# A change to a kernel

A Trainium2 kernel in Tile for eight cores. Each change is traced through the code before it is run; then its result is given, and at the end why.

## The inputs

From the reference program:

~~~python
kernel_name = 'mk_seq_preln_d1_jaxref_r4_509993'
~~~

The reference program's inputs, by name, type and shape, before any split over the cores:

~~~text
L0_attn_x: bfloat16 [4, 1024, 256]
L0_attn_qkv_w: bfloat16 [768, 256]
L0_attn_qkv_b: bfloat16 [768]
L0_attn_proj_w: bfloat16 [256, 256]
L0_attn_proj_b: bfloat16 [256]
L0_ffn_centroids: bfloat16 [8, 256]
L0_ffn_ln_g: bfloat16 [8, 256]
L0_ffn_ln_b: bfloat16 [8, 256]
L0_ffn_w1: bfloat16 [8, 1024, 256]
L0_ffn_b1: bfloat16 [8, 1024]
L0_ffn_w2: bfloat16 [8, 256, 1024]
L0_ffn_b2: bfloat16 [8, 256]
~~~

## The kernel

This version passes the check below. Parts that the changes do not touch are left out, as marked.

~~~python
import contextlib
import numpy as np
import concourse.bass as bass
import concourse.tile as tile
from concourse import mybir
from concourse.kernels.custom_comms.mesh import tile_mesh_allgather_device
from concourse.libnrt import PhysicalAddress, get_dma_mask_from_physical, logical_to_physical_core_id
BF = mybir.dt.bfloat16
F32 = mybir.dt.float32
I16 = mybir.dt.int16
I32 = mybir.dt.int32
ACTF = mybir.ActivationFunctionType
OP = mybir.AluOpType
AX = mybir.AxisListType
P = 128
D = 256
H = 16
S = 1024
Q = 512
E = 8
F = 1024
C = 64
WCOLS = 4360
GROUPS = [list(range(8))]
EPS = 1e-5
SLACK = 0.35
AFILL = 0.5
OVER = 0.5
SAFE = 4 * (70 / 72) ** 2
OVN = C + 0.5
SHARD = ("core_a", "core_b", "hbm")
def input_shard_spec():
    return {
        "L0_attn_x": (("core_a", "core_b"), None, None),
        "L0_ffn_w1": (SHARD, None, None),
        "L0_ffn_w2": (SHARD, None, None),
        "L0_ffn_b1": (SHARD, None),
        "L0_ffn_b2": (SHARD, None),
        "L0_ffn_ln_g": (SHARD, None),
        "L0_ffn_ln_b": (SHARD, None),
    }
def _tables():
    import ml_dtypes
    bf = ml_dtypes.bfloat16
    half = 8
    freqs = 1.0 / 10000.0 ** (np.arange(half, dtype=np.float64) / half)
    pos = np.arange(S, dtype=np.float64)
    ang = pos[:, None] * freqs[None, :]
    row = np.zeros((32, S))
    row[0:8] = np.cos(ang).T
    row[8:16] = np.cos(ang).T
    row[16:24] = np.sin(ang).T
    row[24:32] = np.sin(ang).T
    csk = np.tile(row, (4, 1))
    r = np.arange(P)[:, None]
    c = np.arange(64)[None, :]
    capq = np.stack([
        np.concatenate([np.where(r <= 2 * c + p, 1.0, 0.0), csk[:, p::2], 2.0 * r + p], axis=1) for p in range(2)
    ])
    perm = np.zeros((P, 256))
    for h in range(8):
        for r_ in range(16):
            perm[h * 16 + r_, h * 32 + r_] = 1.0
        for r_ in range(8):
            perm[h * 16 + 8 + r_, h * 32 + 16 + r_] = -1.0
            perm[h * 16 + r_, h * 32 + 24 + r_] = 1.0
    ident = np.eye(P)
    dup = np.zeros((P, P))
    lsel = np.zeros((P, 4))
    for j in range(4):
        lsel[32 * j + 16, j] = 1.0
        for r_ in range(32):
            dup[32 * j + r_ % 16, 32 * j + r_] = 1.0
            dup[32 * j + 16 + r_ % 16, 32 * j + r_] = 1.0
    upper = (np.arange(P)[:, None] < np.arange(P)[None, :]).astype(np.float64)
    row0 = np.zeros((P, P))
    row0[0] = 1.0
    off = np.tile(256.0 * np.arange(E), (P, 2))
    hm = (np.arange(P)[:, None] // 32 == np.arange(16)[None, :] % 4).astype(np.float64)
    ioe = np.tile(8.0 - np.arange(E), (P, 2))
    consta = np.concatenate([ident, perm, dup], axis=1).astype(bf)
    constb = np.concatenate([upper, np.ones((P, P)), row0, lsel, off, ioe, hm], axis=1).astype(bf)
    slots = np.tile((np.arange(E)[:, None] * 256 + np.arange(C)[None, :]).reshape(1, -1), (P, 1)).astype(np.int16)
    return dict(csk=csk.astype(bf), capq=capq.astype(bf), consta=consta, constb=constb, slots=slots)
def kernel(tc: tile.TileContext, ins: dict, outs: list) -> None:
    nc = tc.nc
    out = outs[0]
    T = {k: nc.inline_tensor(v, name="tab_" + k) for k, v in _tables().items()}
    par = nc.sync.snap(nc.sync.partition_id() % 2, min_val=0, max_val=1)
    parq = nc.tensor.snap(nc.tensor.partition_id() % 2, min_val=0, max_val=1)
    x = ins["L0_attn_x"]
    qkv_w = ins["L0_attn_qkv_w"]
    with contextlib.ExitStack() as es:
        cp = es.enter_context(tc.sbuf_pool(name="const", bufs=1))
        wk = es.enter_context(tc.sbuf_pool(name="work", bufs=2))
        pp = es.enter_context(tc.sbuf_pool(name="pexp", bufs=4))
        psS = es.enter_context(tc.psum_pool(name="psS", bufs=2))
        psO = es.enter_context(tc.psum_pool(name="psO", bufs=1))
        psM = es.enter_context(tc.psum_pool(name="psM", bufs=3))
        def sb(shape, dt, name, pool=cp, **kw):
            kw.setdefault("tag", name)
            return pool.tile(shape, dt, name=name, **kw)
        def M(shape=(P, 512), dt=F32):
            return psM.tile(list(shape), dt, name="M")
        warm = sb([P, 1], F32, "warm")
        nc.vector.memset(warm[:], 0.0)
        zero = sb([P, P], BF, "zero")
        nc.vector.memset(zero[:], 0.0)
        mhalf = sb([P, 4], F32, "mhalf")
        nc.vector.memset(mhalf[:], -0.5)
        xk = sb([P, 8, D], BF, "xk")
        xv = x[0].rearrange("(t p) d -> p t d", p=P)
        nc.sync.dma_start(out=xk[:, 0:4, :], in_=xv[:, 0:4, :])
        wq = sb([P, 6, D], BF, "wq")
        wqv = qkv_w.rearrange("(t p) d -> p t d", p=P)
        nc.scalar.dma_start(out=wq[:, 0:4, :], in_=wqv[:, 0:4, :])
        ca = sb([P, 512], BF, "ca")
        nc.sync.dma_start(out=ca[:], in_=T["consta"][:, :])
        ident, perm, dup = ca[:, 0:128], ca[:, 128:384], ca[:, 384:512]
        bq = sb([6, P], BF, "bq")
        nc.sync.dma_start(out=bq[:], in_=ins["L0_attn_qkv_b"].rearrange("(t p) -> t p", p=P))
        w1n = sb([P, 8, D], BF, "w1n")
        nc.scalar.dma_start(out=w1n[:], in_=ins["L0_ffn_w1"][0].rearrange("(t p) d -> p t d", p=P))
        gb = sb([2, D], BF, "gb")
        nc.sync.dma_start(out=gb[0:1, :], in_=ins["L0_ffn_ln_g"][:, :])
        nc.sync.dma_start(out=gb[1:2, :], in_=ins["L0_ffn_ln_b"][:, :])
        b1o = sb([8, P], BF, "b1o")
        nc.sync.dma_start(out=b1o[:], in_=ins["L0_ffn_b1"][0].rearrange("(t p) -> t p", p=P))
        csk = sb([P, S], BF, "csk")
        nc.sync.dma_start(out=csk[:, 0:512], in_=T["csk"][:, 0:512])
        capq = sb([P, 64 + Q + 1], BF, "capq")
        nc.sync.dma_start(out=capq[:], in_=T["capq"][bass.ds(par, 1)].rearrange("o p c -> p (o c)"))
        cap, csq = capq[:, 0:64], capq[:, 64:64 + Q]
        nc.sync.dma_start(out=wq[:, 4:6, :], in_=wqv[:, 4:6, :])
        vb = sb([P, D], BF, "vb")
        nc.sync.dma_start(out=vb[:], in_=ins["L0_attn_qkv_b"][512:768].partition_broadcast(P))
        nc.sync.dma_start(out=xk[:, 4:8, :], in_=xv[:, 4:8, :])
        w2n = sb([P, 2, F], BF, "w2n")
        nc.sync.dma_start(out=w2n[:], in_=ins["L0_ffn_w2"][0].rearrange("(t p) d -> p t d", p=P))
        nc.sync.dma_start(out=csk[:, 512:1024], in_=T["csk"][:, 512:1024])
        b2o = sb([P, D], BF, "b2o")
        nc.sync.dma_start(out=b2o[:], in_=ins["L0_ffn_b2"][0].partition_broadcast(P))
        cb = sb([P, 436], BF, "cb")
        nc.sync.dma_start(out=cb[:], in_=T["constb"][:, :])
        upper, ones, row0 = cb[:, 0:128], cb[:, 128:256], cb[:, 256:384]
        lsel, off, ioe = cb[:, 384:388], cb[:, 388:404], cb[:, 404:420]
        pw = sb([P, 2, D], BF, "pw")
        nc.sync.dma_start(out=pw[:], in_=ins["L0_attn_proj_w"].rearrange("(t p) d -> p t d", p=P))
        cen = sb([E, D], BF, "cen")
        nc.sync.dma_start(out=cen[:], in_=ins["L0_ffn_centroids"][:, :])
        xq = sb([P, 4, D], BF, "xq")
        nc.sync.dma_start(
            out=xq[:].unsqueeze(2),
            in_=x[0].rearrange("(t p two) d -> p t two d", t=4, p=P, two=2)[:, :, bass.ds(par, 1), :],
        )
        pb = sb([P, D], BF, "pb")
# ... lines 157 to 205 left out
        EN = mybir.EngineType
        def keep(n):
            ps = M()
            for _ in range(n):
                nc.tensor.matmul(out=ps[:], lhsT=zero[:, 0:P], rhs=zero[:, 0:1].to_broadcast([P, 512]), start=True, stop=True)
        def A(kind, shape):
            pool = {"S": psS, "O": psO, "M": psM}[kind]
            return pool.tile(list(shape), F32, name=kind)
        def ln_stats(hf):
            for t in range(4 * hf, 4 * hf + 4):
                st = wk.tile([P, 6], F32, name="st")
                nc.vector.bn_stats(out=st[:], in_=xk[:, t, :])
                nc.vector.bn_aggr(out=mv[:, t, :], in_=st[:])
            r = sb([P, 4], F32, "l1_%d" % hf)
            nc.vector.tensor_scalar(out=r[:], in0=mv[:, 4 * hf:4 * hf + 4, 1], scalar1=EPS, scalar2=None, op0=OP.add)
            nc.gpsimd.tensor_tensor(out=r[:], in0=r[:], in1=mhalf[:], op=OP.pow)
            lnr[hf] = r
        lnr = {}
        def ln_xh(hf):
            r = lnr[hf]
            for tt in range(4):
                t = 4 * hf + tt
                nc.vector.tensor_scalar(out=xh[:, t, :], in0=xk[:, t, :], scalar1=mv[:, t, 0:1],
                                        scalar2=r[:, tt:tt + 1], op0=OP.subtract, op1=OP.mult)
        def ln_T(hf, d):
            ps = M((P, 512), BF)
            for tt in range(4):
                nc.tensor.transpose(out=ps[:, tt * P:(tt + 1) * P], in_=xh[:, 4 * hf + tt, d * P:(d + 1) * P],
                                    identity=ident)
            if d == 1 and hf == 0:
                nc.scalar.copy(out=xT[:, d, hf * 512:(hf + 1) * 512], in_=ps[:])
            else:
                nc.vector.tensor_copy(out=xT[:, d, hf * 512:(hf + 1) * 512], in_=ps[:])
        def qkw(qk):
            ps2 = psS.tile([P, 2, 512], F32, name="S")
            for d in range(2):
                for rt in range(2):
                    nc.tensor.matmul(out=ps2[:, d, rt * 256:(rt + 1) * 256],
                                     lhsT=wq[:, 2 * qk + rt, d * P:(d + 1) * P], rhs=perm, start=True, stop=True)
            nc.scalar.copy(out=wT[:, :, qk, :], in_=ps2[:])
        def qkbias():
            ps = M((P, 6), BF)
            nc.tensor.transpose(out=ps[:], in_=bq[:], identity=ident[0:6, 0:6])
            nc.vector.tensor_copy(out=bT[:], in_=ps[:])
            ps = M((P, 8))
            for qk in range(2):
                for g in range(4):
                    nc.tensor.matmul(out=ps[:, qk * 4 + g:qk * 4 + g + 1], lhsT=perm[:, (g % 2) * P:(g % 2 + 1) * P],
                                     rhs=bT[:, 2 * qk + g // 2:2 * qk + g // 2 + 1], start=True, stop=True)
            nc.vector.tensor_copy(out=bias[:].rearrange("p a b -> p (a b)"), in_=ps[:])
        qtmp = {}
        def do_k(hf, g):
            ps = M()
            for d in range(2):
                nc.tensor.matmul(out=ps[:], lhsT=wT[:, d, 1, g * P:(g + 1) * P],
                                 rhs=xT[:, d, hf * 512:(hf + 1) * 512], start=(d == 0), stop=(d == 1))
            nc.vector.scalar_tensor_tensor(out=k32[:, g, hf * 512:(hf + 1) * 512], in0=ps[:],
                                           scalar=bias[:, 1, g:g + 1], in1=csk[:, hf * 512:(hf + 1) * 512],
                                           op0=OP.add, op1=OP.mult)
        def do_q(hf, g):
            ps = M((P, 2, 256))
            for d in range(2):
                nc.tensor.matmul(out=ps[:, 0, :], lhsT=wT[:, d, 0, g * P:(g + 1) * P],
                                 rhs=xT[:, d, hf * 512:(hf + 1) * 512][:, bass.ds(parq, 256, 2)],
                                 start=(d == 0), stop=(d == 1))
            qt = wk.tile([P, 256], BF, name="qt")
            nc.vector.scalar_tensor_tensor(out=qt[:], in0=ps[:, 0, :], scalar=bias[:, 0, g:g + 1],
                                           in1=csq[:, hf * 256:(hf + 1) * 256], op0=OP.add, op1=OP.mult)
            qtmp[hf, g] = (ps, qt)
        def do_qdup(hf, g):
            ps, qt = qtmp.pop((hf, g))
            nc.tensor.matmul(out=ps[:, 1, :], lhsT=dup, rhs=qt[:], start=True, stop=True)
            if hf == 0 and g >= 2:
                nc.scalar.copy(out=q32[:, g, hf * 256:(hf + 1) * 256], in_=ps[:, 1, :])
            else:
                nc.vector.tensor_copy(out=q32[:, g, hf * 256:(hf + 1) * 256], in_=ps[:, 1, :])
            if hf == 1:
                for j in range(4):
                    eng = nc.vector if j < 2 else nc.gpsimd
                    r = slice(32 * j, 32 * j + 32)
                    eng.tensor_copy(out=q32m[g // 2][r, g % 2, j, :], in_=q32[r, g, 256:512])
        def wv():
            ps = M((P, 2, D), BF)
            for d in range(2):
                for rt in range(2):
                    nc.tensor.transpose(out=ps[:, d, rt * P:(rt + 1) * P], in_=wq[:, 4 + rt, d * P:(d + 1) * P],
                                        identity=ident)
            nc.scalar.copy(out=wvT[:], in_=ps[:])
        def do_v(k2):
            ps = M((P, 2, D))
            for i in range(2):
                kt = 2 * k2 + i
                for d in range(2):
                    nc.tensor.matmul(out=ps[:, i, :], lhsT=xT[:, d, kt * P:(kt + 1) * P], rhs=wvT[:, d, :],
                                     start=(d == 0), stop=(d == 1))
            nc.vector.tensor_tensor(out=v32[:, 2 * k2:2 * k2 + 2, :, 0:16],
                                    in0=ps[:].rearrange("p i (h r) -> p i h r", r=16),
                                    in1=vb[:].rearrange("p (h r) -> p h r", r=16).unsqueeze(1).to_broadcast(
                                        [P, 2, H, 16]), op=OP.add)
        def w_small():
            ps = M((P, 12), BF)
            for d in range(2):
                nc.tensor.transpose(out=ps[:, 2 * d:2 * d + 2], in_=gb[:, d * P:(d + 1) * P], identity=ident[0:2, 0:2])
            nc.tensor.transpose(out=ps[:, 4:12], in_=b1o[:], identity=ident[0:8, 0:8])
            nc.vector.tensor_copy(out=gbT[:].rearrange("p a b -> p (a b)"), in_=ps[:, 0:4])
            nc.vector.tensor_copy(out=lnbT[:], in_=ps[:, 0:4].rearrange("p (a b) -> p a b", b=2)[:, :, 1])
            nc.vector.tensor_copy(out=b1T[:], in_=ps[:, 4:12])
        def do_w(i):
            ps = M((P, 8, P), BF)
            pf = ps[:].rearrange("p a b -> p (a b)")
            if i < 2:
                for ft in range(8):
                    nc.tensor.transpose(out=ps[:, ft, :], in_=w1n[:, ft, i * P:(i + 1) * P], identity=ident)
                nc.scalar.copy(out=w1r[:, i, :], in_=pf)
                nc.vector.tensor_scalar(out=mineA[:, i * 1024:(i + 1) * 1024], in0=pf, scalar1=gbT[:, i, 0:1],
                                        scalar2=None, op0=OP.mult)
            else:
                for k in range(8):
                    ft, dt = (i - 2) * 4 + k // 2, k % 2
                    nc.tensor.transpose(out=ps[:, k, :], in_=w2n[:, dt, ft * P:(ft + 1) * P], identity=ident)
                if i == 2:
                    nc.scalar.copy(out=mineB[:, (i - 2) * 1024:(i - 1) * 1024], in_=pf)
                else:
                    nc.scalar.copy(out=mineB[:, (i - 2) * 1024:(i - 1) * 1024], in_=pf)
        def w_bias_a():
            ps = M((P, 8))
            for i in range(16):
                ft, d = i // 2, i % 2
                nc.tensor.matmul(out=ps[:, ft:ft + 1], lhsT=w1r[:, d, ft * P:(ft + 1) * P], rhs=lnbT[:, d:d + 1],
                                 start=(d == 0), stop=(d == 1))
            nc.vector.tensor_tensor(out=b1p[:], in0=ps[:], in1=b1T[:], op=OP.add)
            nc.vector.tensor_scalar(out=mineB[:, 2048:2056], in0=b1p[:], scalar1=-1.0, scalar2=None, op0=OP.mult)
        def w_bias_b():
            ps = M((P, D))
            for ft in range(8):
                nc.tensor.matmul(out=ps[:], lhsT=b1p[:, ft:ft + 1].to_broadcast([P, P]),
                                 rhs=mineB[:, ft * 256:(ft + 1) * 256], start=(ft == 0), stop=(ft == 7))
            nc.vector.tensor_tensor(out=mineB[:, 2056:2312], in0=ps[:], in1=b2o[:], op=OP.add)
        ptiles = {}
        ptiles_used = []
        def widths(hf, m):
            res = []
            o = 0
            for kt in (2 * m + 1, 2 * m):
                c0 = max(0, 64 * kt - 256 * hf)
                res.append((kt, c0, 256 - c0, o))
                o += 256 - c0
            return res, o
        stiles = {}
        def do_s(u):
            with tc.high_priority():
                do_s_(u)
        def do_e(u):
            with tc.high_priority():
                do_e_(u)
        def do_s_(u):
            hf, g, m, pr = u
            res, W = widths(hf, m)
            ps = psS.tile([P, 2, 512], F32, name="S")
            if hf == 0 and u != (0, 0, 0, 0):
                nc.tensor.matmul(out=ps[:, 0, :], lhsT=zero[:, 0:P], rhs=zero[:, 0:1].to_broadcast([P, 512]),
                                 start=True, stop=True)
            for kt, c0, w, o in res:
                for jj in range(2):
                    j = 2 * pr + jj
                    if hf == 1:
                        nc.tensor.matmul(out=ps[:, jj, o:o + w], lhsT=k32[:, g, kt * P:(kt + 1) * P],
                                         rhs=q32m[g // 2][:, g % 2, j, c0:256], start=True, stop=True)
                        continue
                    nc.tensor.matmul(out=ps[:, jj, o:o + w],
                                     lhsT=k32[32 * j:32 * j + 32, g, kt * P:(kt + 1) * P],
                                     rhs=q32[32 * j:32 * j + 32, g, hf * 256 + c0:hf * 256 + 256],
                                     start=True, stop=True)
            stiles[u] = ps
        def do_e_(u):
            hf, g, m, pr = u
            res, W = widths(hf, m)
            ps = stiles.pop(u)
            if 2 * m >= 4 * hf:
                ring = ptd if hf else ptda
                pt = ring[len(ptiles_used) % len(ring)]
                ptiles_used.append(u)
                o = 64
            else:
                pt = pp.tile([P, 2, 512], BF, name="pt")
                o = 0
            nc.scalar.activation(out=pt[:, :, o:o + W], in_=ps[:, :, 0:W], func=ACTF.Exp, scale=asc[:])
            if o:
                w1 = res[0][2]
                v = pt[:, :, 64:64 + 2 * w1].rearrange("p j (b c) -> p j b c", b=2)[:, :, :, 0:64]
                eng = nc.vector if pr == 1 or (hf, g, m) == (1, 3, 3) else nc.gpsimd
                eng.tensor_tensor(out=v, in0=v,
                                  in1=cap.unsqueeze(1).unsqueeze(1).to_broadcast([P, 2, 2, 64]), op=OP.mult)
            ptiles[u] = pt
        otiles = {}
        def do_pv(hf, g, m):
            res, W = widths(hf, m)
            if m == 0:
                otiles[hf, g] = psO.tile([P, 512], F32, name="O")
            ob = otiles[hf, g]
            o_ = ob[:, 0:2 * 4 * 17].rearrange("p (q j r) -> p q j r", q=2, j=4)
            pts = [ptiles.pop((hf, g, m, pr)) for pr in range(2)]
            last = (hf, g, m) == (1, 3, 3)
            for _ in range(2 * last):
                nc.tensor.matmul(out=ob[:], lhsT=zero[:, 0:P], rhs=zero[:, 0:1].to_broadcast([P, 512]), start=False,
                                 stop=False, skip_group_check=True)
            gap = 64 if 2 * m >= 4 * hf else 0
            first = m == 0
            for j in range(4):
                for kt, c0, w, o in res:
                    for qt in range(c0 // P, 2):
                        s = gap + o + P * qt - c0
                        nc.tensor.matmul(out=o_[:, qt, j, :], lhsT=pts[j // 2][:, j % 2, s:s + P],
                                         rhs=v32[:, kt, 4 * g + j, 0:17], start=first, stop=(kt == 4 * hf + 3),
                                         skip_group_check=True)
                        first = False
            for _ in range(3 * last):
                nc.tensor.matmul(out=ob[:, 136:512], lhsT=zero[:, 0:P], rhs=zero[:, 0:1].to_broadcast([P, 376]),
                                 start=False, stop=True, skip_group_check=True)
        def norm_a(hf, g):
            o_ = otiles.pop((hf, g))[:, 0:2 * 4 * 17].rearrange("p (q j r) -> p q j r", q=2, j=4)
            rl = wk.tile([P, 2, 4], F32, name="rl")
            nc.vector.reciprocal(out=rl[:], in_=o_[:, :, :, 16])
            nc.vector.tensor_tensor(
                out=an[:, 2 * hf:2 * hf + 2, g // 2, (g % 2) * 64:(g % 2) * 64 + 64].rearrange(
                    "p q (j r) -> p q j r", r=16),
                in0=o_[:, :, :, 0:16], in1=rl[:].unsqueeze(3).to_broadcast([P, 2, 4, 16]), op=OP.mult)
        def norm_t(hf, c):
            ps = M((P, 2, P), BF)
            for i in range(2):
                nc.tensor.transpose(out=ps[:, i, :], in_=an[:, 2 * hf + i, c, :], identity=ident)
            nc.vector.tensor_copy(out=attnT[:, c, hf * 256:(hf + 1) * 256], in_=ps[:].rearrange("p a b -> p (a b)"))
        chl = sb([E, 2, D], BF, "chl")
        def prep_0():
            sm = sb([E, 1], F32, "sm")
            nc.scalar.activation(out=chl[:, 1, :], in_=cen[:], func=ACTF.Copy, accum_out=sm[:])
            nc.gpsimd.tensor_scalar(out=sm[:], in0=sm[:], scalar1=1.0 / D, scalar2=None, op0=OP.mult)
            cc_ = sb([E, D], F32, "cc_")
            nc.gpsimd.tensor_scalar(out=cc_[:], in0=cen[:], scalar1=sm[:], scalar2=None, op0=OP.subtract)
            nc.gpsimd.tensor_copy(out=chl[:, 0, :], in_=cc_[:])
            nc.gpsimd.tensor_tensor(out=chl[:, 1, :], in0=cc_[:], in1=chl[:, 0, :], op=OP.subtract)
        def prep_T(dt):
            ps = M((P, 2, P), BF)
            for c in range(2):
                nc.tensor.transpose(out=ps[:, c, :], in_=pw[:, dt, c * P:(c + 1) * P], identity=ident)
            nc.vector.tensor_copy(out=projT[:, :, dt * P:(dt + 1) * P], in_=ps[:])
        def prep_c():
            ps = M((P, 36), BF)
            for d in range(2):
                for i in range(2):
                    nc.tensor.transpose(out=ps[:, d * 16 + i * 8:d * 16 + i * 8 + 8],
                                        in_=chl[:, i, d * P:(d + 1) * P], identity=ident[0:8, 0:8])
            nc.tensor.transpose(out=ps[:, 32:34], in_=pbr[:], identity=ident[0:2, 0:2])
            nc.vector.tensor_copy(out=cT[:].rearrange("p a b -> p (a b)"), in_=ps[:, 0:32])
            nc.vector.tensor_copy(out=pbT[:], in_=ps[:, 32:34])
        def prep_cw():
            ps = M((P, 2, 8))
            for g in range(2):
                for i in range(4):
                    dt, hl = i // 2, i % 2
                    nc.tensor.matmul(out=ps[:, g, :], lhsT=pw[:, dt, g * P:(g + 1) * P],
                                     rhs=cT[:, dt, hl * 8:hl * 8 + 8], start=(i == 0), stop=(i == 3))
            nc.vector.tensor_copy(out=projT[:, :, 256:264], in_=ps[:])
            nc.vector.tensor_tensor(out=projT[:, :, 264:272], in0=ps[:], in1=projT[:, :, 256:264], op=OP.subtract)
        def prep_x(d):
            ps = M((P, 4, P), BF)
            for t in range(4):
                nc.tensor.transpose(out=ps[:, t, :], in_=xq[:, t, d * P:(d + 1) * P], identity=ident)
            nc.vector.tensor_copy(out=xqT[:, d, :], in_=ps[:].rearrange("p a b -> p (a b)"))
        x2t = {}
        aft = {}
        def proj_pre(t, exact=False):
            hf, i = t // 2, t % 2
            if i == 0:
                x2t[hf] = A("S" if exact else "M", (P, 2, 256))
                aft[hf] = A("S" if exact else "M", (P, 5, 8))
                nc.tensor.matmul(out=aft[hf][:, 2:4, :], lhsT=ident, rhs=off.rearrange("p (t e) -> p t e", e=8),
                                 start=True, stop=False, skip_group_check=True)
            ps, af = x2t[hf][:, i, :], aft[hf][:, i, :]
            nc.tensor.matmul(out=ps, lhsT=ident, rhs=xq[:, t, :], start=(i == 0), stop=False, skip_group_check=True)
            nc.tensor.matmul(out=ps, lhsT=row0, rhs=pb[:], start=False, stop=False, skip_group_check=True)
            for d in range(2):
                for k in range(2):
                    nc.tensor.matmul(out=af, lhsT=xqT[:, d, t * P:(t + 1) * P], rhs=cT[:, d, 8 * k:8 * k + 8],
                                     start=False, stop=False, skip_group_check=True)
                for k in range(2):
                    nc.tensor.matmul(out=af, lhsT=pbT[:, d:d + 1].to_broadcast([P, P]),
                                     rhs=cT[:, d, 8 * k:8 * k + 8], start=False, stop=False, skip_group_check=True)
        def proj_g(t, g):
            hf, i = t // 2, t % 2
            a = attnT[:, g, t * P:(t + 1) * P]
            for k in range(2):
                nc.tensor.matmul(out=aft[hf][:, i, :], lhsT=a, rhs=projT[:, g, 256 + 8 * k:264 + 8 * k], start=False,
                                 stop=(g == 1), skip_group_check=True)
            nc.tensor.matmul(out=x2t[hf][:, i, :], lhsT=a, rhs=projT[:, g, 0:256], start=False, stop=(g == 1),
                             skip_group_check=True)
        gt = {}
        iv = ioe.rearrange("p (t e) -> p t e", e=8)
        def gate_a(hf):
            ts = [2 * hf, 2 * hf + 1]
            mx = wk.tile([P, 2], F32, name="mx")
            nc.vector.tensor_reduce(out=mx[:], in_=aft[hf][:, 0:2, :], axis=AX.X, op=OP.max)
            sc = wk.tile([P, 2, 8], F32, name="sc")
            for i, t in enumerate(ts):
                nc.vector.scalar_tensor_tensor(out=sc[:, i, :], in0=aft[hf][:, i, :], scalar=mx[:, i:i + 1],
                                               in1=iv[:, i, :], op0=OP.is_ge, op1=OP.mult)
            fi = wk.tile([P, 2], F32, name="fi")
            nc.vector.tensor_reduce(out=fi[:], in_=sc[:], axis=AX.X, op=OP.max)
            o2 = oh[:, 2 * hf:2 * hf + 2, :]
            nc.vector.tensor_tensor(out=o2, in0=iv, in1=fi[:].unsqueeze(2).to_broadcast([P, 2, 8]), op=OP.is_equal)
            gt[hf] = mx
        def gate_s(hf):
            ts = [2 * hf, 2 * hf + 1]
            sts = []
            for t in ts:
                st = wk.tile([P, 6], F32, name="st")
                nc.vector.bn_stats(out=st[:], in_=x2t[hf][:, t % 2, :])
                sts.append(st)
            for t, st in zip(ts, sts):
                nc.vector.bn_aggr(out=mv2[:, t, :], in_=st[:])
            var = mv2[:, 2 * hf:2 * hf + 2, 1]
            rh = wk.tile([P, 4], F32, name="rh")
            nc.vector.tensor_scalar(out=rh[:, 0:2], in0=var, scalar1=1.0 + EPS, scalar2=EPS * EPS, op0=OP.mult,
                                    op1=OP.add)
            nc.vector.tensor_scalar(out=rh[:, 2:4], in0=var, scalar1=EPS, scalar2=None, op0=OP.add)
            nc.gpsimd.tensor_tensor(out=rh[:], in0=rh[:], in1=mhalf[:], op=OP.pow)
            nm = wk.tile([P, 2], F32, name="nm")
            nc.gpsimd.tensor_tensor(out=nm[:], in0=mv2[:, 2 * hf:2 * hf + 2, 0], in1=rh[:, 0:2], op=OP.mult)
            nc.gpsimd.tensor_scalar(out=nm[:], in0=nm[:], scalar1=-1.0, scalar2=None, op0=OP.mult)
            rr = rh[:, 2:4]
            mr = wk.tile([P, 2], F32, name="mr")
            nc.gpsimd.tensor_tensor(out=mr[:], in0=mv2[:, 2 * hf:2 * hf + 2, 0], in1=rr, op=OP.mult)
            r1 = wk.tile([P, 2], F32, name="r1")
            nc.gpsimd.tensor_scalar(out=r1[:], in0=rr, scalar1=1.0, scalar2=None, op0=OP.add)
            th = wk.tile([P, 2], F32, name="th")
            nc.gpsimd.tensor_tensor(out=th[:], in0=gt.pop(hf)[:], in1=rr, op=OP.mult)
            gt["rh", hf] = rh, nm
            gt["base", hf] = r1, mr, th
        def gate_rank(hf):
            o2 = oh[:, 2 * hf:2 * hf + 2, :]
            rk = aft[hf][:, 2:4, :]
            nc.tensor.matmul(out=rk, lhsT=upper, rhs=o2, start=False, stop=False, skip_group_check=True)
            nc.tensor.matmul(out=rk[:, 1, :], lhsT=ones, rhs=oh[:, 2 * hf, :], start=False, stop=True,
                             skip_group_check=True)
            gt["rk", hf] = rk
        def gate_sel(hf):
            ts = [2 * hf, 2 * hf + 1]
            o2 = oh[:, 2 * hf:2 * hf + 2, :]
            rk = gt.pop(("rk", hf))
            p8 = wk.tile([P, 2, 8], F32, name="p8")
            nc.vector.tensor_tensor(out=p8[:], in0=rk, in1=o2, op=OP.mult)
            nc.vector.tensor_reduce(out=pos[:, 2 * hf:2 * hf + 2], in_=p8[:], axis=AX.X, op=OP.add)
            for t in ts:
                nc.vector.tensor_scalar(out=sel[:, t, :], in0=slots[:], scalar1=pos[:, t:t + 1], scalar2=None,
                                        op0=OP.is_equal)
        def gate_hat(hf):
            rh, nm = gt.pop(("rh", hf))
            t = 2 * hf
            nc.vector.tensor_scalar(out=hat[:, t, :], in0=x2t[hf][:, t % 2, :], scalar1=mv2[:, t, 0:1],
                                    scalar2=rh[:, 0:1], op0=OP.subtract, op1=OP.mult)
            nc.scalar.activation(out=hat[:, t + 1, :], in_=x2t[hf][:, 1, :], func=ACTF.Identity,
                                 bias=nm[:, 1:2], scale=rh[:, 1:2])
        def gate_base(hf):
            r1, mr, th = gt.pop(("base", hf))
            for i, t in enumerate((2 * hf, 2 * hf + 1)):
                nc.vector.tensor_scalar(out=base[:, t, :], in0=x2t[hf][:, i, :], scalar1=r1[:, i:i + 1],
                                        scalar2=mr[:, i:i + 1], op0=OP.mult, op1=OP.subtract)
            nc.scalar.activation(out=th[:], in_=th[:], func=ACTF.Tanh, scale=0.5)
            nc.gpsimd.tensor_scalar(out=alpha[:, 2 * hf:2 * hf + 2], in0=th[:], scalar1=0.5, scalar2=0.5, op0=OP.mult,
                                    op1=OP.add)
        def gate_all(hf):
            gate_a(hf)
            gate_s(hf)
            gate_rank(hf)
            gate_sel(hf)
            gate_hat(hf)
            gate_base(hf)
        late = []
        def gather_mm(hf, d, kind="M"):
            ps = A(kind, (P, 512))
            for i in range(2):
                t = 2 * hf + i
                nc.tensor.matmul(out=ps[:], lhsT=hat[:, t, d * P:(d + 1) * P], rhs=sel[:, t, :],
                                 start=(i == 0), stop=(i == 1))
            gt["g", hf, d] = ps
        def gather_ev(hf, d):
            ps = gt.pop(("g", hf, d))
            if d == 1 or ("gather", 0, 0) in late:
                nc.scalar.copy(out=xg[:, hf, d, :], in_=ps[:])
            else:
                nc.vector.tensor_copy(out=xg[:, hf, d, :], in_=ps[:])
        def gather(hf, d):
            gather_mm(hf, d)
            gather_ev(hf, d)
        def mkselT(hf):
            ps = psM.tile([P, 4, 256], BF, name="M")
            for pr in range(4):
                for i in range(2):
                    nc.tensor.transpose(out=ps[:, pr, i * P:(i + 1) * P],
                                        in_=sel[:, 2 * hf + i, pr * P:(pr + 1) * P], identity=ident)
            nc.scalar.copy(out=selT[:, hf], in_=ps[:])
        hts = {}
        def ffn1_mm(hf, e, kind="M"):
            ps = A(kind, (P, 8, C))
            for f in range(8):
                for d in range(2):
                    nc.tensor.matmul(out=ps[:, f, :],
                                     lhsT=everyA[:, e, d * 1024 + f * P:d * 1024 + (f + 1) * P],
                                     rhs=xg[:, hf, d, e * C:(e + 1) * C], start=(d == 0), stop=(d == 1))
            hts[hf, e] = ps
        def ffn1_ev(hf, e):
            ps = hts[hf, e]
            ht = wk.tile([P, 8, C], BF, name="ht", bufs=4)
            nc.vector.tensor_tensor(out=ht[:], in0=ps[:],
                                    in1=everyB[:, e, 2048:2056].unsqueeze(2).to_broadcast([P, 8, C]), op=OP.max)
            hts[hf, e] = ht
        def ffn1(hf, e, kind="M"):
            ffn1_mm(hf, e, kind)
            ffn1_ev(hf, e)
        def ffn2_mm(hf, pr, kind="M"):
            ps = A(kind, (P, D))
            h2 = [hts.pop((hf, 2 * pr + i)) for i in range(2)]
            for f in range(8):
                for i in range(2):
                    nc.tensor.matmul(out=ps[64 * i:64 * i + 64, :], lhsT=h2[i][:, f, :],
                                     rhs=everyB[:, 2 * pr + i, f * 256:(f + 1) * 256],
                                     start=(f == 0), stop=(f == 7), skip_group_check=True)
            gt["y", hf, pr] = ps
        def ffn2_ev(hf, pr):
            ps = gt.pop(("y", hf, pr))
            nc.vector.tensor_tensor(out=ysb[:, hf, pr, :], in0=ps[:], in1=cep[:, pr, :], op=OP.add)
        def ffn2(hf, pr, kind="M"):
            ffn2_mm(hf, pr, kind)
            ffn2_ev(hf, pr)
        def mkcep():
            ev = everyB[:, :, 2056:2312].rearrange("p (r two) d -> p two r d", two=2)
            for i in range(2):
                nc.gpsimd.tensor_copy(out=cep[64 * i:64 * i + 64], in_=ev[64 * i:64 * i + 64, i])
        cps = {}
        def comb_mm(hf, pr):
            if pr == 0:
                cps[hf] = [M((P, D)) for _ in range(2)]
            for i in range(2):
                nc.tensor.matmul(out=cps[hf][i][:], lhsT=selT[:, hf, pr, i * P:(i + 1) * P], rhs=ysb[:, hf, pr, :],
                                 start=(pr == 0), stop=(pr == 3))
        def comb_ev(hf):
            for i in range(2):
                t = 2 * hf + i
                nc.vector.scalar_tensor_tensor(out=fin[:, hf, i * D:(i + 1) * D], in0=cps[hf][i][:],
                                               scalar=alpha[:, t:t + 1], in1=base[:, t, :], op0=OP.mult, op1=OP.add)
        ov = out.rearrange("b (t q two) d -> b q two t d", t=4, q=P, two=2)
        def store(hf, cs):
            for c in cs:
                src = fin[:, hf, :] if c == 0 else allf[:, c, hf, :]
                nc.sync.dma_start(out=ov[c // 2][:, c % 2, 2 * hf:2 * hf + 2, :],
                                  in_=src.rearrange("p (t d) -> p t d", t=2))
# ... lines 662 to 665 left out
        def gram(qk):
# ... lines 667 to 673 left out
            rs = wk.tile([P, 4], F32, name="rs")
            nc.vector.tensor_reduce(out=rs[:], in_=ps[:], axis=AX.X, op=OP.add, apply_absolute_value=True)
            b2 = wk.tile([P, 4], F32, name="b2")
# ... lines 677 to 679 left out
        def gram_flag():
            g16 = wk.tile([P, 2], BF, name="g16")
            nc.vector.tensor_copy(out=g16[:], in_=gr[:])
            ps = M((P, 2, P))
            for qk in range(2):
                nc.tensor.matmul(out=ps[:, qk, :], lhsT=g16[:, qk:qk + 1].to_broadcast([P, P]), rhs=ident, start=True,
                                 stop=True)
            m2 = wk.tile([P, 2], F32, name="m2")
            nc.vector.tensor_reduce(out=m2[:], in_=ps[:], axis=AX.X, op=OP.max)
            nc.vector.tensor_tensor(out=atf[:], in0=m2[:, 0:1], in1=m2[:, 1:2], op=OP.mult)
            nc.vector.tensor_scalar(out=asc[:], in0=atf[:], scalar1=SAFE, scalar2=0.25, op0=OP.is_le, op1=OP.mult)
        def check_mm(hf):
            for i in range(2):
                nc.tensor.matmul(out=aft[hf][0:1, 4, :], lhsT=ones[:, 0:1], rhs=oh[:, 2 * hf + i, :], start=False,
                                 stop=(i == 1), skip_group_check=True)
        def check(hf):
            mn = wk.tile([1, 1], F32, name="mn")
            nc.vector.tensor_reduce(out=mn[:], in_=aft[hf][0:1, 4, :], axis=AX.X, op=OP.max)
            fl = wk.tile([1, 2], I32, name="fl")
            nc.gpsimd.tensor_scalar(out=fl[:, 0:1], in0=asc[0:1, :], scalar1=0.125, scalar2=None, op0=OP.is_lt)
            nc.gpsimd.tensor_scalar(out=fl[:, 1:2], in0=mn[:], scalar1=OVN, scalar2=None, op0=OP.is_gt)
            nc.gpsimd.tensor_tensor(out=fl[:, 1:2], in0=fl[:, 0:1], in1=fl[:, 1:2], op=OP.add)
            flags[hf] = fl
        def exact_attn(hf):
            qlim = wk.tile([P, 2], F32, name="qlim", bufs=1)
# ... lines 705 to 707 left out
            hm = wk.tile([P, 16], F32, name="hm", bufs=1)
# ... lines 709 to 715 left out
            qx = wk.tile([P, P], BF, name="qx", bufs=1)
            vx = wk.tile([P, 8, 32], BF, name="vx", bufs=1)
            sm4 = wk.tile([P, 4], F32, name="sm4", bufs=1)
            with tc.For_i(0, 2) as t:
# ... lines 720 to 724 left out
                with tc.For_i(0, 16) as h:
# ... lines 726 to 729 left out
                    ps = psS.tile([P, 2, 512], F32, name="S")
# ... lines 731 to 741 left out
                    pt_ = psO.tile([P, 8, P], BF, name="O")
# ... lines 743 to 750 left out
                pa = psO.tile([P, 2, P], BF, name="O")
# ... lines 752 to 759 left out
        def exact_ffn(hf):
# ... lines 761 to 764 left out
            ps = psO.tile([P, 2, 256], BF, name="O")
# ... lines 766 to 770 left out
            hx = wk.tile([P, 256], BF, name="hx", bufs=1)
            nb = wk.tile([P, 1], F32, name="nb", bufs=1)
            yx = sb([P, 2, D], F32, "yx", tag="w2n")
            ohf = wk.tile([P, 2], F32, name="ohf", bufs=1)
# ... lines 775 to 778 left out
                    def ev(o, w, src=everyB):
                        return src[:, bass.ds(e, 1), bass.ds(o, w)].rearrange("p a b -> p (a b)")
# ... lines 781 to 800 left out
        def guard(hf):
            fl = flags.pop(hf)
            ENG = [EN.PE, EN.Activation, EN.DVE, EN.Pool, EN.SP]
            va = nc.values_load(fl[0:1, 1:2], engines=ENG, skip_runtime_bounds_check_because="only compared")
            with tc.If(va > 0):
                vs = nc.values_load(fl[0:1, 0:1], engines=ENG, skip_runtime_bounds_check_because="only compared")
                with tc.If(vs > 0):
                    exact_attn(hf)
                exact_ffn(hf)
# ... lines 810 to 812 left out
        LAT = dict(gate_a=1.2, gate_rank=.3, gate_hat=3.2, gate_sel=1.8, gate_s=0., check_mm=0., ln_xh=2.5, na=1.2,
# ... lines 814 to 816 left out
        def add(cost, fn, *a, tag=None, deps=()):
            fq.append((cost, fn, a, tag or (fn.__name__,) + a, tuple(deps)))
        def ready_at(q):
            return max([0.] + [done.get(d, 1e9) + LAT.get(d[0], 1.2) for d in q[4]])
        def run1(i=0):
            q = fq[i]
            for d in q[4]:
                assert d in done, (q[3], d)
            tp[0] = max(tp[0], ready_at(q) if q[0] else 0.) + q[0]
            fq.pop(i)
            print('EMIT', round(tp[0],2), q[3]); q[1](*q[2])
            done[q[3]] = max(tp[0], ready_at(q))
        def pump(limit):
            while True:
                for i, q in enumerate(fq):
                    if q[0] and ready_at(q) > tp[0] + .1:
                        continue
                    if any(d not in done for d in q[4]) or (q[0] and tp[0] + OVER * q[0] > limit):
                        continue
                    run1(i)
                    break
                else:
                    return
        def need(tag):
            if tag in done:
                return
            i = [q[3] for q in fq].index(tag)
            for d in fq[i][4]:
                need(d)
            run1([q[3] for q in fq].index(tag))
# ... lines 847 to 882 left out
            ln_stats(1)
            prep_0()
        pend = []
        if True:
            def gathA():
                inc = cc.remote_dma_broadcast_einops(everyA[:], mineA[:], remote_sem=cc.sems[2],
                                                     repeat="R p f -> S p R f")
                cc.wait_inc(cc.sems[2], inc, acquire=[everyA[:]])
            def gathB():
                inc = cc.remote_dma_broadcast_einops(everyB[:], mineB[:], remote_sem=cc.sems[3],
                                                     repeat="R p f -> S p R f")
                cc.wait_inc(cc.sems[3], inc, acquire=[everyB[:]])
            def q_zero():
                q32m.append(sb([P, 2, 4, 256], BF, "q32n", tag="w2n"))
                for i in range(8):
                    nc.gpsimd.memset(q32m[1][:, i // 4, i % 4, :], 0.0)
            def qk(hf, g, deps=()):
                add(.27, do_q, hf, g, deps=deps)
                add(.53, do_k, hf, g, deps=deps)
                add(.13, do_qdup, hf, g, tag=("qk", hf, g), deps=[("do_q", hf, g), ("do_k", hf, g)])
            add(.55, do_w, 1)
            qk(0, 2)
            add(.0, gathA)
            add(.55, do_w, 2)
            qk(0, 3)
            add(0., ln_xh, 1)
            add(.55, do_w, 3)
            add(.27, w_bias_a)
            add(.27, ln_T, 1, 0)
            add(.27, ln_T, 1, 1)
            qk(1, 0)
            add(.9, w_bias_b)
            add(.0, gathB)
            add(.0, q_zero)
            add(.55, do_v, 2)
            add(.55, do_v, 3, tag="vB")
            def flush(auto=False):
                while pend:
                    hf, g, m = pend.pop(0)
                    do_pv(hf, g, m)
                    tp[0] += (8 if m % 2 and (hf == 0 or m == 3) else 16 if hf else 12) * .025 + .03
                    if m == (1 if hf == 0 else 3):
                        norm_a(hf, g)
                        done["na", hf, g] = tp[0]
                        if hf == 1 and g == 1:
                            fq.insert(0, (.14, norm_t, (1, 0), ("norm_t", 1, 0), (("na", 1, 1),)))
            b = 0.
            for n, u in enumerate(units[:16]):
                print('UNIT', n, u, round(tp[0],2), round(ta[0],2)); do_e(u)
                v = units[n + 2]
                if v[2] == 0 and v[3] == 0 and v[:2] != (0, 0):
                    tag = ("qk",) + v[:2]
                    while tag not in done:
                        run1()
                do_s(v)
                if u[3] == 1:
                    if pend:
                        q = pend[1:]
                        del pend[1:]
                        flush()
                        pend += q
                    pend.append(u[:3])
                b = AFILL
                while fq and b > 0:
                    b -= fq[0][0]
                    run1()
            while fq:
                run1()
        with tc.manual_schedule(engines={EN.PE}):
            tp[0] = ta[0] = 0.
            done = {k: 0. for k in done}
            xt = []
            qk(1, 1, xt)
            add(.14, norm_t, 0, 0, deps=[("na", 0, 1)])
            qk(1, 2, xt + [("q_zero",)])
            add(.14, prep_T, 0)
            add(.14, prep_T, 1)
            add(.2, prep_c)
            add(.27, prep_x, 0)
            add(.27, prep_x, 1)
            add(.14, norm_t, 0, 1, deps=[("na", 0, 3)])
            add(.25, prep_cw, deps=[("prep_c",)])
            qk(1, 3, xt + [("q_zero",)])
            pre = [("qk", 1, 2), ("qk", 1, 3), ("prep_x", 0), ("prep_x", 1), ("prep_c",)]
            pj = [("prep_cw",), ("prep_T", 0), ("prep_T", 1)]
            add(.4, proj_pre, 0, deps=pre)
            add(.4, proj_pre, 1, deps=[("proj_pre", 0)])
            for g in range(2):
                for t in range(2):
                    add(.18, proj_g, t, g, deps=[("proj_pre", 1), ("norm_t", 0, g)] + pj)
            pd = [("proj_g", 0, 1), ("proj_g", 1, 1)]
            add(.0, gate_a, 0, deps=pd)
            add(.0, gate_s, 0, deps=pd + [("gate_a", 0)])
            add(.1, gate_rank, 0, deps=[("gate_a", 0)])
            add(.0, gate_sel, 0, deps=[("gate_rank", 0)])
            add(.02, check_mm, 0, deps=[("gate_rank", 0)])
            add(.0, check, 0, deps=[("check_mm", 0)])
            add(.0, gate_hat, 0, deps=[("gate_s", 0), ("gate_rank", 0)])
            add(.0, gate_base, 0, deps=[("gate_hat", 0)])
            for d in range(2):
                add(.53, gather, 0, d, deps=[("gate_hat", 0), ("gate_sel", 0)])
            add(.55, mkselT, 0, deps=[("gate_sel", 0)])
            sdone = {16: 0., 17: .3}
            eend = {}
            def e_cost(n):
                return 2 * widths(units[n][0], units[n][2])[1] / 1200. + .14
            for n, u in list(enumerate(units))[16:]:
                print('UNIT', n, u, round(tp[0],2), round(ta[0],2)); do_e(u)
                eend[n] = max(ta[0], sdone[n] + .2) + e_cost(n)
                ta[0] = eend[n]
                if n + 4 < len(units):
                    v = units[n + 4]
                    if v[2] == 0 and v[3] == 0 and v[:2] != (0, 0) and v[:2] != (0, 1):
                        need(("qk",) + v[:2])
                if n + 2 < len(units):
                    v = units[n + 2]
                    do_s(v)
                    w = widths(v[0], v[2])[1]
                    tp[0] = max(tp[0], eend[n] + .1) + (2 * w * .00052 if v[0] else w * .00052 + .35)
                    sdone[n + 2] = tp[0]
                if u[3] == 0:
                    flush()
                else:
                    pend.append(u[:3])
                if n + 1 < len(units):
                    pump(max(ta[0], sdone[n + 1] + .2) + e_cost(n + 1) + SLACK)
            late = [q[3] for q in fq]
            while fq and fq[0][1] not in (gather, mkselT):
                run1()
            fq = []
            for t in (2, 3):
                proj_pre(t)
            flush()
            for t in (2, 3):
                proj_g(t, 0)
            for d in range(2):
                if ("gather", 0, d) in late:
                    gather_mm(0, d, "S")
        with tc.manual_schedule(engines={EN.PE, EN.Activation, EN.DVE, EN.Pool}):
            for d in range(2):
                if ("gather", 0, d) in late:
                    gather_ev(0, d)
            norm_t(1, 1)
            if ("mkselT", 0) in late:
                mkselT(0)
            guard(0)
            for t in (2, 3):
                proj_g(t, 1)
            ffn1_mm(0, 0, "S")
            gate_a(1)
            ffn1_mm(0, 1, "S")
            gate_rank(1)
            check_mm(1)
            ffn1_mm(0, 2, "M")
            gate_s(1)
            ffn1_mm(0, 3, "O")
            gate_sel(1)
            mkcep()
            ffn1_ev(0, 0)
            gate_hat(1)
            ffn1_mm(0, 4, "S")
            ffn1_ev(0, 2)
            gather_mm(1, 0, "M")
            ffn1_ev(0, 3)
            gather_mm(1, 1, "O")
            gather_ev(1, 0)
            gather_ev(1, 1)
            ffn1_ev(0, 1)
            ffn1_mm(0, 5, "S")
            ffn2_mm(0, 0, "O")
            check(1)
            ffn1_ev(0, 4)
            ffn1_mm(0, 6, "S")
            ffn1_ev(0, 5)
            ffn2_ev(0, 0)
            ffn2_mm(0, 1, "O")
            ffn1_mm(0, 7, "S")
            ffn1_ev(0, 6)
            ffn2_ev(0, 1)
            ffn1_mm(1, 0, "M")
            ffn1_ev(0, 7)
            ffn2_mm(0, 2, "O")
            ffn1_mm(1, 1, "S")
            gate_base(1)
            mkselT(1)
            ffn1_ev(1, 0)
            ffn2_ev(0, 2)
            ffn2_mm(0, 3, "O")
            ffn1_mm(1, 2, "S")
            ffn1_ev(1, 1)
            ffn2_ev(0, 3)
            ffn1_ev(1, 2)
            ffn1_mm(1, 3, "S")
            for pr in range(4):
                comb_mm(0, pr)
            ffn1_ev(1, 3)
            comb_ev(0)
            ffn2_mm(1, 0, "O")
            ffn2_ev(1, 0)
            ks = {4: "S", 5: "S", 6: "M", 7: "S"}
            for pr in range(1, 4):
                if pr < 3:
                    for e in (2 * pr + 2, 2 * pr + 3):
                        ffn1(1, e, ks[e])
                ffn2_mm(1, pr, "O")
                comb_mm(1, pr - 1)
                ffn2_ev(1, pr)
            comb_mm(1, 3)
            comb_ev(1)
            guard(1)
        for hf in range(2):
            for arm in tc.SwitchCoreId([EN.Pool, EN.SP], n=128):
                rank = arm.logical % 8
                if rank == 0:
                    store(hf, [0])
                    n = 0
                    for r in range(1, 8):
                        src = logical_to_physical_core_id(arm.logical + r)
                        n += get_dma_mask_from_physical(src, arm.pa.phys).bit_count()
                    cc.wait_inc(cc.sems[hf], n, acquire=[allf[:, :, hf, :]])
                    store(hf, range(1, 8))
                else:
                    dst = logical_to_physical_core_id(arm.logical - rank)
                    pa = PhysicalAddress.from_phys(dst)
                    cc.remote_dma(allf[:, rank, hf, :], fin[:, hf, :], remote_sem=cc.sems[hf], pid=pa.pnc,
                                  routing_id=pa.rid, dma_engine_mask=get_dma_mask_from_physical(arm.pa.phys, dst))
~~~

## The check

Each version is built for the chip and then run in the instruction-level simulator with its race detector on. The run must end, and the outputs must be finite and agree with the reference within bounds. A version can fail by a data race, a semaphore race, a deadlock, NaN or inf, wrong values, a read of memory that it has not written, or a refusal by the build. The simulator fills memory that was never written with NaN and refuses most reads of bytes that still belong to an earlier tile. Tile gives a tile its slot at its first write; tiles of one tag take their slots in the order in which the code first writes them, while other ready work may be reordered; a deadlock over slots is found when the kernel is built.

## Change 1, to the kernel above

~~~diff
--- before.py
+++ after.py
@@ -23,7 +23,7 @@
 WCOLS = 4360
 GROUPS = [list(range(8))]
 EPS = 1e-5
-SLACK = 0.35
+SLACK = 0.7
 AFILL = 0.5
 OVER = 0.5
 SAFE = 4 * (70 / 72) ** 2
@@ -406,7 +406,7 @@
             o_ = ob[:, 0:2 * 4 * 17].rearrange("p (q j r) -> p q j r", q=2, j=4)
             pts = [ptiles.pop((hf, g, m, pr)) for pr in range(2)]
             last = (hf, g, m) == (1, 3, 3)
-            for _ in range(2 * last):
+            for _ in range(1 * ((hf, g) == (1, 3))):
                 nc.tensor.matmul(out=ob[:], lhsT=zero[:, 0:P], rhs=zero[:, 0:1].to_broadcast([P, 512]), start=False,
                                  stop=False, skip_group_check=True)
             gap = 64 if 2 * m >= 4 * hf else 0
@@ -1010,9 +1010,9 @@
             while fq and fq[0][1] not in (gather, mkselT):
                 run1()
             fq = []
+            flush()
             for t in (2, 3):
                 proj_pre(t)
-            flush()
             for t in (2, 3):
                 proj_g(t, 0)
             for d in range(2):
@@ -1034,50 +1034,52 @@
             gate_rank(1)
             check_mm(1)
             ffn1_mm(0, 2, "M")
+            ffn1_mm(0, 3, "O")
             gate_s(1)
-            ffn1_mm(0, 3, "O")
+            ffn1_ev(0, 0)
+            ffn1_ev(0, 1)
             gate_sel(1)
             mkcep()
-            ffn1_ev(0, 0)
-            gate_hat(1)
+            ffn2_mm(0, 0, "S")
             ffn1_mm(0, 4, "S")
             ffn1_ev(0, 2)
+            gate_hat(1)
+            ffn1_ev(0, 3)
             gather_mm(1, 0, "M")
-            ffn1_ev(0, 3)
             gather_mm(1, 1, "O")
             gather_ev(1, 0)
             gather_ev(1, 1)
-            ffn1_ev(0, 1)
+            ffn2_ev(0, 0)
+            ffn1_ev(0, 4)
             ffn1_mm(0, 5, "S")
-            ffn2_mm(0, 0, "O")
+            ffn1_mm(0, 6, "S")
             check(1)
-            ffn1_ev(0, 4)
-            ffn1_mm(0, 6, "S")
+            ffn2_mm(0, 1, "O")
             ffn1_ev(0, 5)
-            ffn2_ev(0, 0)
-            ffn2_mm(0, 1, "O")
             ffn1_mm(0, 7, "S")
+            ffn2_ev(0, 1)
             ffn1_ev(0, 6)
-            ffn2_ev(0, 1)
-            ffn1_mm(1, 0, "M")
+            ffn2_mm(0, 2, "O")
+            ffn1_mm(1, 0, "S")
             ffn1_ev(0, 7)
-            ffn2_mm(0, 2, "O")
+            gate_base(1)
+            ffn2_ev(0, 2)
+            ffn2_mm(0, 3, "O")
             ffn1_mm(1, 1, "S")
-            gate_base(1)
             mkselT(1)
             ffn1_ev(1, 0)
-            ffn2_ev(0, 2)
-            ffn2_mm(0, 3, "O")
             ffn1_mm(1, 2, "S")
+            ffn2_ev(0, 3)
             ffn1_ev(1, 1)
-            ffn2_ev(0, 3)
+            ffn1_mm(1, 3, "S")
+            comb_mm(0, 0)
+            comb_mm(0, 1)
+            comb_mm(0, 2)
+            comb_mm(0, 3)
             ffn1_ev(1, 2)
-            ffn1_mm(1, 3, "S")
-            for pr in range(4):
-                comb_mm(0, pr)
-            ffn1_ev(1, 3)
             comb_ev(0)
             ffn2_mm(1, 0, "O")
+            ffn1_ev(1, 3)
             ffn2_ev(1, 0)
             ks = {4: "S", 5: "S", 6: "M", 7: "S"}
             for pr in range(1, 4):
~~~

### Trace

1. The hunks, in order.
 - `SLACK = 0.7`: a larger `pump` limit in the second half of attention. It changes emission order on PE, and so the order of first writes for tag M (3 slots, one bank each).
 - `do_pv`: the two zero matmuls at (1,3,3) become one at each m of (hf,g) = (1,3). They write `ob`, the single bank of psO, with `start=False`.
 - `flush()` moves ahead of `proj_pre(2)` and `proj_pre(3)`; tags O and M.
 - The feed-forward list is reordered; `ffn2_mm(0, 0, "S")` and `ffn1_mm(1, 0, "S")` change tag; the `comb_mm` loop is unrolled. Tags S (2 slots of two banks), O (1), M (3) and `ht` (bufs=4).

2. SLACK. Can `pump` emit something before its inputs exist? It skips any entry with `any(d not in done for d in q[4])`, and `need` and `run1` are unchanged, so declared dependencies still hold.
 The other risk is M slots. `do_q` keeps its `ps` until `do_qdup`, so three open `do_q` tiles followed by a `do_k` would stop PE. `pump` rescans from index 0 after each emission. With the default latency 1.2 (part of the LAT table is left out) and without the score steps, `do_q(1,1)` ends near .27, `do_k(1,1)` near .80, and its dup is ready near 2.0. By then `norm_t` and `do_q(1,2)` fit, and the first dup likely precedes `do_q(1,3)`. Two tiles are open and the third slot rotates. Score steps only move `tp` further on.
 `proj_pre` takes two M slots, but its deps name `("qk", 1, 2)` and `("qk", 1, 3)`, and (1,1) stands ahead of both in the list. One slot remains for gathers and transposes, each drained by its own copy. No cycle is found here.

3. The `late` list may change with SLACK. If a gather was emitted in the pump, `gather_mm(0, d, "S")` and `gather_ev(0, d)` are both skipped by the same test; if late, both run. `mkselT` is likewise tested. The drain `while fq and fq[0][1] not in (gather, mkselT)` still runs gate work first, since that is added ahead of the gathers; `norm_t(1,0)` is inserted at index 0. Closed.

4. Zero matmuls, m = 1, 2, 3 of (1,3). `ob` already had its `start=first` matmul at m = 0. Adding `zero.T @ zero` to columns 0..135 adds 0. In columns 136..511 the bit is clear at m = 1, so zeros are written; later trips add zero. `norm_a` reads only `ob[:, 0:2 * 4 * 17]`, columns 0..135. Values unchanged.

5. Zero matmul, m = 0 of (1,3). `otiles[hf, g] = psO.tile(...)` is new, and the zero matmul is now its first write, with `start=False`, ahead of the `start=first` matmul. Does stale content survive? The previous tile (1,2) left bits set on columns 0..135. The Trainium skill's PSUM page says a matmul without first_mm adds where the bit is set and overwrites where clear, so these columns briefly hold the old finite sums plus 0, and 136..511 become 0.
 The next matmul, j = 0, qt = 0, has `start=True`. It clears the bits of the whole 2 KiB bank on all four quadrants (M = 128) and overwrites its 17 columns. The remaining seven (qt, j) blocks find their bits clear at first touch and overwrite. At m = 0 of hf = 1, c0 = 0 for kt 1 and 0, so all eight blocks are touched. No stale value reaches `norm_a`.

6. Is the accumulate at m = 0 itself a refused read? Its explicit operands are only `zero`; the near-memory add touches old bytes that are finite, because (1,2) wrote columns 0..135. It cannot be settled from the code whether the simulator counts that add as a read of an earlier tile. The result is discarded by step 5. Ordering is sound: this write takes the single O slot, so it waits for the release by `norm_a(1, 2)`. This stays as the main residual risk, for G.

7. `flush()` before `proj_pre`. `flush` runs `do_pv(1,3,3)` on O and `norm_a(1, 3)`; `proj_pre` allocates `x2t[1]` and `aft[1]` on M. They share no tile. `norm_t(1, 0)` is not inserted late, since that needs g == 1. `proj_g(t, 0)` follows both, as before. Closed.

8. Slots at the start of the fixed list. `ffn1_mm(0,0)` takes S-a, `(0,1)` S-b, `(0,2)` the third M slot, since `x2t[1]` and `aft[1]` hold two, and `(0,3)` O. Evictions (0,0) and (0,1) release both S slots and fill ht 0 and 1. `ffn2_mm(0,0,"S")` takes S-a and reads ht 0 and 1, both written; `ffn1_mm(0,4)` takes S-b. Evictions (0,2) and (0,3) free M and O, just before `gather_mm(1,0,"M")` and `(1,1,"O")`. Both gathers need `hat` and `sel`: `gate_hat(1)` and `gate_sel(1)` stand earlier. `ffn2_ev(0,0)` needs `cep`; `mkcep()` stands earlier.

9. Middle. `ffn2_ev(0,0)` frees S-a and `ffn1_ev(0,4)` S-b, reusing ht 0, whose reader was `ffn2_mm(0,0)`. Then (0,5) and (0,6) take S. `ffn2_mm(0,1,"O")` reads ht 2 and 3, with O free after `gather_ev(1,1)`. `ffn1_ev(0,5)` frees S-a for (0,7); `ffn1_ev(0,6)` reuses ht 2 after its reader and frees S-b for `ffn1_mm(1,0,"S")`. `ffn2_ev(0,1)` precedes `ffn2_mm(0,2,"O")`. `gate_base(1)` still follows `gate_s` and `gate_a`, and precedes `comb_ev(1)`.

10. Last. `ffn1_ev(0,7)` frees S-a for (1,1); `ffn1_ev(1,0)` S-b for (1,2); `ffn1_ev(1,1)` S-a for (1,3). `ffn2_ev(0,3)` precedes `comb_mm(0, 3)`, so all four `ysb` blocks are written. `cps[0]` takes two M slots; `aft[1]` was released after `check(1)`, `x2t[1]` after `gate_base(1)`, and `selT`'s tile by its scalar copy. `ffn1_ev(1,2)` uses the ht slot of 6, read by `ffn2_mm(0,3)`. `ffn2_mm(1,0,"O")` reads evictions (1,0) and (1,1); `ffn1_ev(1,3)` precedes `ffn2_mm(1,1)`. In the loop, (1,4) takes S-b and (1,5) S-a; (1,6) takes the M slot beside `cps[1]`. No cycle.

11. `A("S", (P, D))` needs 1 KiB in a 4 KiB slot. Its outputs at partitions 0 and 64 cover separate quadrants, so each `start` clears only its own half. Legal.

12. Weighing: order, slots and values close. The riskiest new access is the zero matmul ahead of `start=first` at m = 0; the whole-bank clear by that `start` closes it for values. A pass is the forecast, with G as the remaining doubt.

Verdict before the run: it passes the check (chance of passing: 62 in 100).

### Result

The version read memory that it had not written, or went out of bounds.

~~~text
concourse.bass_interp.WorkerFailure: Worker process crashed during simulation: 1 (exit code 1), 2 (exit code 1), 3 (exit code 1), 4 (exit code 1), 5 (exit code 1), 6 (exit code 1), 7 (exit code 1), 8 (exit code 1)
Worker 1 raised RuntimeError: Attempt to read data for psum tensor O_1423 (id: 107) accessed memory that's potentially conflicting with
- O_1264 (line 404, id: 94)
(The other workers' errors are in this exception's `raised`, and on stderr.)
~~~

## Trying a fix

Step 6 left this fault open. The refused read of O_1423, likely the (1,3) tile, is the zero matmul's add at m = 0; O_1264 from line 404 is likely the (1,2) tile. The first write must overwrite: `start=(m == 0)` supplies that and keeps every added matmul.

~~~diff
--- before.py
+++ after.py
@@ -408,5 +408,5 @@
             last = (hf, g, m) == (1, 3, 3)
             for _ in range(1 * ((hf, g) == (1, 3))):
-                nc.tensor.matmul(out=ob[:], lhsT=zero[:, 0:P], rhs=zero[:, 0:1].to_broadcast([P, 512]), start=False,
+                nc.tensor.matmul(out=ob[:], lhsT=zero[:, 0:P], rhs=zero[:, 0:1].to_broadcast([P, 512]), start=(m == 0),
                                  stop=False, skip_group_check=True)
             gap = 64 if 2 * m >= 4 * hf else 0
~~~

At m = 0 the zero matmul now clears the bank's bits and overwrites all 512 columns, so nothing of the earlier tile is read. The `start=first` matmul then clears again, and the other blocks overwrite. At m = 1 to 3 the zeros add nothing to columns 0 to 135. Slots and order stay as built. The remaining risks are two starts in one bank and a fault later in the reordered feed-forward list, which this stop may have hidden. Chance of passing: 86 in 100.

The patched version passed the check.

The pass confirms that with `start=(m == 0)` the refused read is gone and that the reordered feed-forward list runs to the end; the patched version was not run on a chip. It cures the fault and gives up nothing of the change: one zero matmul still runs at each m of (1, 3). No run tested the other hunks alone. The patch alters only the first zero matmul on the (1, 3) tile, so the pass bears out that O_1423 is that tile; that O_1264 is the (1, 2) tile stays an inference, since the list of units is left out.

## Why change 1 failed

The rule is the one on the Trainium skill's PSUM page: a matmul without first_mm adds wherever the written bit is set, so its result depends on the old contents. The check refuses such a dependence on an earlier tile's bytes, even if the result is overwritten later. Before the change `range(2 * last)` kept these matmuls at m = 3, after the `start=first` matmul of m = 0 had cleared the bank's bits.

On a chip the PSUM page implies no harm to the result: the following `start=True` matmul clears the bank's bits over all four quadrants, every column block used is then overwritten, and `norm_a` reads only columns 0 to 135 (not run).

The trace in hindsight. Step 6 failed. It asked the right question and then wrote that it "cannot be settled from the code whether the simulator counts that add as a read of an earlier tile", leaving G as a residue. The check's text says that the simulator refuses most reads of bytes that still belong to an earlier tile, and by the PSUM rule that step 5 itself cited, adding where the bit is set uses the old value.

Step 5's value argument was right but answered a different question, and step 12 let it close the access.

Step 2 said that `proj_pre` takes two M slots and leaves one; that agrees with `bufs=3`. Step 11's 1 KiB in a 4 KiB S slot also recounts correctly. The slot order of steps 8 to 10 is unchanged in the patched version, which passed.

To carry over. When an accumulating matmul (`start=False`) is moved or repeated, check on every trip that a `start=True` matmul on the same tile, in the same bank and over the quadrants that it writes, or a memset of zero over the columns that it writes, precedes it. As first write on a reused bank it adds to the previous tile's bytes wherever their written bits are set, even if the sum is later overwritten.
